# A change to a kernel

A Trainium2 kernel in raw Bass. Each change is traced through the code before it is run; then its result is given, and at the end why.

## The inputs

From the reference program:

~~~python
kernel_name = 'mk_flamingo_gated_d1_seqx_r4_16dc65'
~~~

The reference program's inputs, by name, type and shape:

~~~text
x: float32 [8, 256, 512]
ctx_2048: float32 [8, 256, 512]
mask_SxS2_bc0: bool [256, 256]
mask_BxS2_bk0: bool [8, 256]
g_xattn: float32 [1]
g_ffn: float32 [1]
L0_xattn_Wq: float32 [512, 512]
L0_xattn_bq: float32 [512]
L0_xattn_Wk: float32 [128, 512]
L0_xattn_bk: float32 [128]
L0_xattn_Wv: float32 [128, 512]
L0_xattn_bv: float32 [128]
L0_xattn_Wo: float32 [512, 512]
L0_xattn_bo: float32 [512]
L0_ffn_gate_w: float32 [512, 1536]
L0_ffn_up_w: float32 [512, 1536]
L0_ffn_down_w: float32 [1536, 512]
L0_ffn_gate_scale: float32 [1536]
L0_ffn_up_scale: float32 [1536]
L0_ffn_down_scale: float32 [512]
~~~

## The kernel

This version passes the check below. Parts that the changes do not touch are left out, as marked.

~~~python
import concourse.bass as bass
from concourse import mybir
from contextlib import ExitStack
NB, L, D = 8, 256, 512
H, G, HD = 32, 8, 16
HPG = H // G
F = 1536
P = 128
TT = L // P
KT = D // P
FT = F // P
PAIRS = H // 2
KV = G * HD
SX = 4.0
SWQK = 16.0
SWVO = 256.0
SQK = SX * SWQK
SSC = SQK * SQK * 4.0
SM = 2048.0
SA = 64.0
SF = 64.0
BIG = 1.0e30
STEPS = 32
SUMS_AT = 2
WHEN = {
    ("load_c", 0): -62, ("cT", 0): -60, ("cT", 1): -58, ("k", 0): -56, ("put_k", 0): -55, ("get_k", 0): -31,
    ("load_x", 0): -62, ("stats1", 0): -60, ("power", 0): -59, ("shift1", 0): -59, ("norm1", 0): -51,
    ("xT", 0): -50, ("xT", 1): -44, ("q", 0): -38, ("q", 1): -36, ("put_q", 0): -34, ("get_q", 0): -31,
    ("v", 0): -30, ("pad_row", 0): -30, ("padc", 0): -2,
    ("mrow", 0): -5, ("rows", 0): -4, ("mrow", 1): 11, ("rows", 1): 12,
    ("gather", 0): 19, ("den", 0): 35, ("gather", 1): 35, ("recip", 0): 39, ("load_xb", 0): 18, ("add_bo", 0): 21,
    ("spread", 0): 42, ("split_att", 0): 43, ("spread", 1): 44, ("split_att", 1): 45,
    ("out", 0): 48, ("out", 1): 50, ("power", 1): 51, ("shift2", 0): 51, ("norm2", 0): 53,
    ("x2T", 0): 54, ("x2T", 1): 56,
    **{("gu", c): 59 + 2 * c for c in range(FT)}, **{("fuse", c): 60 + 2 * c for c in range(FT)},
    **{("fsplit", c): 62 + 2 * c for c in range(FT)},
    ("down_a", 0): 83, ("down_b", 0): 85, ("down_a", 1): 87, ("down_b", 1): 89,
    ("add_y", 0): 86, ("store", 0): 87, ("add_y", 1): 90, ("store", 1): 91,
}
ROWS_AT = ((WHEN["mrow", 1] - SUMS_AT) // 4, (WHEN["mrow", 0] + STEPS - SUMS_AT) // 4)
CHAINS = {
    "a": [("cT", 0), ("cT", 1), ("k", 0), ("xT", 0), ("xT", 1), ("q", 0), ("q", 1), ("v", 0)],
    "b": [("spread", 0), ("spread", 1), ("out", 0), ("out", 1), ("x2T", 0), ("x2T", 1)],
    "c": [("gu", c) for c in range(FT)] + [("down", 0), ("down", 1)],
}
A_USES, B_USES, C_USES = (len(chain) for chain in CHAINS.values())
A_HIGH = A_USES - 1
A_PLACE = {piece: n + 1 for n, piece in enumerate(CHAINS["a"])}
BANK = {
    **{piece: 0 for chain in "ab" for piece in CHAINS[chain]},
    **{piece: 1 + n % 2 for n, piece in enumerate(CHAINS["c"])},
}
SETUP = ["Wk", "columns", "Wq0", "Wq1", "Wq2", "Wq3", "Wv", "mask", "Wo0", "Wo1", "Wo2", "Wo3"]
SETUP_AT = {0: (0, 2), 5: (2, 6), 22: (6, 8), 28: (8, 12)}
GATES_AT = 24
RING = 4
def bank_waits(piece, b):
    when = {**WHEN, ("down", 0): WHEN["down_a", 0], ("down", 1): WHEN["down_a", 1]}
    lines, counts = list(when), {}
    for name, chain in CHAINS.items():
        last = []
# ... lines 62 to 71 left out
def past(eng, sem, count):
    if not isinstance(count, int) or count > 0:
        eng.wait_ge(sem, count)
def place(j):
    at = L * (2 * (j % 2) + j // 2)
    return slice(at, at + L)
def there(r, off):
    return not isinstance(r, int) or 0 <= r + off < NB
def xattn_ffn(nc, x, ctx, mask_qk, mask_pad, g_att, g_ffn, Wq, bq, Wk, bk, Wv, bv, Wo, bo,
              gate_w, up_w, down_w, gate_s, up_s, down_s, ident_in, spread_in, out):
    f32, f16, f8, u8 = mybir.dt.float32, mybir.dt.float16, mybir.dt.float8e4, mybir.dt.uint8
    ALU, ACT, AX = mybir.AluOpType, mybir.ActivationFunctionType, mybir.AxisListType
    es = ExitStack()
    with es:
        def sb(name, shape, dt):
            return es.enter_context(nc.sbuf_tensor(name, shape, dt))
        def sem(name):
            return es.enter_context(nc.semaphore(name))
# ... lines 90 to 94 left out
        ident, spread = sb("ident", [P, P], f32), sb("spread", [2 * H, KT, P], f16)
# ... lines 96 to 109 left out
        xin, xn = sb("xin", [P, TT, D], f32), sb("xn", [P, TT, D], f32)
        cin = sb("cin", [P, TT, D], f32)
        xh, xl = sb("xh", [P, KT, L], f16), sb("xl", [P, KT, L], f16)
        ch, cl = sb("ch", [P, KT, L], f16), sb("cl", [P, KT, L], f16)
        qh, ql = sb("qh", [P, KT, L], f16), sb("ql", [P, KT, L], f16)
        kh, kl = sb("kh", [P, L], f16), sb("kl", [P, L], f16)
        qs = [sb(f"qs{i}", [P, PAIRS, L], f16) for i in range(2)]
        ks = [sb(f"ks{i}", [P, G, L], f16) for i in range(2)]
        va = [sb(f"va{i}", [P, TT, G, 32], f32) for i in range(2)]
        mq = [sb(f"mq{i}", [P, TT, L], f32) for i in range(2)]
        padrow = sb("padrow", [P, L], f32)
        padc = [sb(f"padc{i}", [P, TT], f32) for i in range(2)]
        mx, junk = sb("mx", [P, TT, H], f32), sb("junk", [P, 2 * HPG, L], mybir.dt.bfloat16)
        nm_h, nm_l = sb("nm_h", [H // 2, L], f16), sb("nm_l", [H // 2, L], f16)
        ws = sb("ws", [P, 4, HPG, L], f32)
        un = sb("un", [P, G, L], f32)
        att_u, att, den, rden = sb("att_u", [P, KT, L], f32), sb("att", [P, KT, L], f32), sb("den", [H, L], f32), sb("rden", [H, L], f32)
        rd = sb("rd", [2 * H, L], f16)
        at_h, at_l = sb("at_h", [P, KT, L], f16), sb("at_l", [P, KT, L], f16)
        xb, x2n = sb("xb", [P, TT, D], f32), sb("x2n", [P, TT, D], f32)
        x2 = [sb(f"x2_{i}", [P, TT, D], f32) for i in range(2)]
        h2_h, h2_l = sb("h2_h", [P, KT, L], f16), sb("h2_l", [P, KT, L], f16)
        th, ga = sb("th", [P, RING, L], f32), sb("ga", [P, RING, L], f32)
# ... lines 133 to 145 left out
        sc = [es.enter_context(nc.psum_tensor(f"sc{i}", [P, 2 * D], f32)) for i in range(2)]
        av = es.enter_context(nc.psum_tensor("av", [P, D], f32))
        work = [es.enter_context(nc.psum_tensor(f"work{i}", [P, D], f32)) for i in range(3)]
        q_dram = nc.dram_tensor("q_scratch", [2, D, L], f16, kind="Internal").ap()
        k_dram = nc.dram_tensor("k_scratch", [2, KV, L], f16, kind="Internal").ap()
# ... lines 151 to 154 left out
        ld_x, ld_c, ld_xb = sem("ld_x"), sem("ld_c"), sem("ld_xb")
# ... lines 156 to 159 left out
        a_ready, a_high, a_free = sem("a_ready"), sem("a_high"), sem("a_free")
        b_ready, b_free = sem("b_ready"), sem("b_free")
        c_ready, c_free = sem("c_ready"), sem("c_free")
        stats = [sem("stats1"), sem("stats2")]
# ... lines 164 to 166 left out
        shift = [sem("shift1"), sem("shift2")]
        normed = [sem("normed1"), sem("normed2")]
# ... lines 169 to 171 left out
        exp_done, av_ready, un_ready = sem("exp_done"), sem("av_ready"), sem("un_ready")
        mr_ready, mr_high, mr_free, mr_in = sem("mr_ready"), sem("mr_high"), sem("mr_free"), sem("mr_in")
# ... lines 174 to 183 left out
        x_v = x.rearrange("b (t p) f -> b p t f", p=P)
        c_v = ctx.rearrange("b (t p) f -> b p t f", p=P)
# ... lines 186 to 190 left out
        def iterations(eng, steps):
            for r in (-2, -1, 0, 1):
                steps(r, r % 2)
            with eng.Fori(1, 3) as j:
                for odd in (0, 1):
                    steps(2 * j + odd, odd)
            for r in (6, 7, 8, 9):
                steps(r, r % 2)
        def pieces(r, par, step):
            for (name, n), at in WHEN.items():
                if at % STEPS == step and there(r, -(at // STEPS)):
                    yield name, n, r - at // STEPS, (par - at // STEPS) % 2
        def m_unit(r, step):
            u, k = step // 4, step % 4
            if k > 1:
                return None
            off, g = (0, 5 + u) if u < 3 else (1, u - 3)
            return (off, g, k) if there(r, off) else None
        def weight(name):
            if name in ("Wk", "Wv"):
                return (wk_h[:, :, :], wk_l[:, :, :], SWQK) if name == "Wk" else (wv_h[:, :, :], wv_l[:, :, :], SWVO)
            k = int(name[2])
            return (wq_h[:, k, :], wq_l[:, k, :], SWQK) if name[1] == "q" else (wo_h[:, k, :], wo_l[:, k, :], SWVO)
        block = es.enter_context(nc.Block())
        @block.sync
        def _(sp):
            def passed(s, n):
                past(sp, s, n)
                if not isinstance(n, int):
                    sp.sem_inc(sp_passed, 1)
            sp.dma_start(ident[:, :], ident_in).then_inc(ld_ident, 16)
            sp.dma_start(st_k[:, :], Wk).then_inc(ld_wk, 16)
            sp.dma_start(cin[:, :, :], c_v[0]).then_inc(ld_c, 16)
            sp.dma_start(padc_u8[:, :], mask_pad.rearrange("b (t p) -> (b t) p", p=P)).then_inc(ld_cols, 16)
            sp.dma_start(rows_in[row_bq:row_bk, :], bq.rearrange("(t p) -> t p", p=P)).then_inc(ld_cols, 16)
            sp.dma_start(rows_in[row_bk:row_gs, :], bk.rearrange("(t p) -> t p", p=P)).then_inc(ld_cols, 16)
            sp.dma_start(rows_in[row_gs:row_us, :], gate_s.rearrange("(t p) -> t p", p=P)).then_inc(ld_cols, 16)
            sp.dma_start(rows_in[row_us:row_us + FT, :], up_s.rearrange("(t p) -> t p", p=P)).then_inc(ld_cols, 16)
            sp.dma_start(xin[:, :, :], x_v[0]).then_inc(ld_x, 16)
            sp.dma_start(st_q[:, :, :], Wq.rearrange("(t p) i -> p t i", p=P)).then_inc(ld_wq, 16)
            sp.dma_start(st_v[:, :], Wv).then_inc(ld_wv, 16)
# ... lines 232 to 234 left out
            sp.dma_start(tg[:, 1:2], g_ffn.partition_broadcast(P)).then_inc(ld_small, 16)
            sp.dma_start(spread[:, :, :], spread_in).then_inc(ld_small, 16)
            sp.dma_start(tgbo[:, :], bo.partition_broadcast(P)).then_inc(ld_small, 16)
            sp.dma_start(dsb[:, :], down_s.partition_broadcast(P)).then_inc(ld_small, 16)
# ... lines 239 to 242 left out
                sp.sem_inc(stored[t], 16)
            def slab(s):
                sp.wait_ge(f8_done, s - 1)
                dst = st_f[s % 2][:, :]
                if s >= 2 * KT:
                    dst = dst.rearrange("p (c n) -> p c n", c=3)
                sp.dma_start(dst, slabs[s][0]).then_inc(ld_f[s % 2], 16)
            def steps(r, par):
                for step in range(STEPS):
                    if isinstance(r, int) and r == -2 and step == 20:
                        sp.wait_ge(set_ready, 6)
                        sp.dma_start(st_q[:, :, :], Wo.rearrange("(t p) i -> p t i", p=P)).then_inc(ld_wo, 16)
                    for name, n, b, odd in pieces(r, par, step):
                        first = isinstance(b, int) and b == 0
                        if name == "load_x" and not first:
                            passed(normed[0], 2 * b)
                            sp.dma_start(xin[:, :, :], x_v[b]).then_inc(ld_x, 16)
                        if name == "load_c" and not first:
                            passed(a_ready, A_USES * (b - 1) + A_PLACE["cT", 1])
                            sp.dma_start(cin[:, :, :], c_v[b]).then_inc(ld_c, 16)
                        if name == "load_xb":
                            passed(b_free, B_USES * (b - 1) + 4)
                            sp.dma_start(xb[:, :, :], x_v[b]).then_inc(ld_xb, 16)
                        if name == "put_q":
                            passed(a_free, A_USES * b + A_PLACE["q", 1])
# ... lines 268 to 294 left out
                        if name == "rows":
                            passed(mr_free, 2 * b + n + 1)
                            for v, rows in ((0, nm_h), (1, nm_l)):
                                for hf in range(2):
                                    row = 64 * hf + 3 * HD + v
                                    sp.dma_start(qs[odd][row:row + 1, 8 * n:8 * n + 8, :],
                                                 rows[8 * hf:8 * hf + 8, :]).then_inc(mr_in, 16)
                        if name == "den":
                            passed(un_ready, 8 * (b + 1))
# ... lines 304 to 327 left out
        def _(pool):
            def passed(s, n):
                past(pool, s, n)
                if not isinstance(n, int):
                    pool.sem_inc(pool_passed, 1)
# ... lines 333 to 338 left out
            for i in range(2):
                last = pool.memset(ks[i][:, :, :], SM).then_inc(sm_rows, 1)
            pool.wait_ge(consts_pool, 1)
            def power(which, count):
                passed(vareps[which], count)
                pool.tensor_tensor(rs[which][:, :], ve[which][:, :], mhalf[:, :], ALU.pow).then_inc(rstd[which], 1)
            def pad_row(b, p_):
                if isinstance(b, int) and b == 0:
                    pool.wait_ge(ld_rows, 16)
                    pool.wait_ge(masks_f, 2)
                passed(mq_ready, 2 * b)
                pool.tensor_copy(padrow[:, :], padr_u8[:, b, :]).then_inc(mq_sum, 1)
                passed(mq_sum, 2 * b + 1)
                pool.tensor_scalar(padrow[:, :], padrow[:, :], -BIG, None, ALU.mult).then_inc(mq_sum, 1)
                passed(mq_sum, 2 * b + 2)
                passed(m_free, 16 * (b - 1))
                for t in range(TT):
                    pool.tensor_tensor(mq[p_][:, t, :], mask_q[:, t, :], padrow[:, :], ALU.add).then_inc(mq_ready, 1)
            def steps(r, par):
                for step in range(STEPS):
                    for name, n, b, odd in pieces(r, par, step):
                        if name == "pad_row":
                            pad_row(b, odd)
                        if name == "power":
                            power(n, b + 1)
                        if name == "fuse":
                            passed(c_free, C_USES * b + n + 1)
                            passed(fl_ready, FT * b + n + 1)
                            pool.tensor_tensor(ff[:, n % RING, :], ga[:, n % RING, :], up[:, n % RING, :],
                                               ALU.mult).then_inc(ff_done, 1)
                        if name == "fsplit":
                            split_low(b, n)
                        if name == "split_att":
                            passed(at_high, 2 * b + n + 1)
                            pool.tensor_tensor(at_l[:, 2 * n:2 * n + 2, :], att[:, 2 * n:2 * n + 2, :],
                                               at_h[:, 2 * n:2 * n + 2, :], ALU.subtract).then_inc(at_ready, 1)
                        if name == "add_y":
                            passed(c_free, C_USES * b + FT + n + 1)
                            pool.tensor_tensor(yt[:, n, :], yt[:, n, :], x2[odd][:, n, :], ALU.add).then_inc(y_ready, 1)
                        if name == "add_bo":
                            if isinstance(b, int) and b == 0:
                                pool.wait_ge(gates_ready, 1)
                            passed(ld_xb, 16 * (b + 1))
                            for t in range(TT):
                                last = pool.tensor_tensor(xb[:, t, :], xb[:, t, :], tgbo[:, :], ALU.add)
                            last.then_inc(xb_ready, 1)
                        if name == "padc":
                            if isinstance(b, int) and b == 0:
                                pool.wait_ge(columns_ready, 1)
                            passed(t_free, 16 * (b - 1))
                            cols = (padc_all[:, TT * b:TT * b + TT] if isinstance(b, int) else
                                    padc_all[:, bass.ds(TT * b, TT)])
                            pool.tensor_copy(padc[odd][:, :], cols).then_inc(padc_ready, 1)
            def split_low(b, c):
                passed(ff_high, FT * b + c + 1)
                if c == 0:
                    passed(c_ready, C_USES * b)
                pool.tensor_tensor(f_l[:, c, :], ff[:, c % RING, :], f_h[:, c, :], ALU.subtract).then_inc(fl_ready, 1)
            iterations(pool, steps)
        @block.scalar
        def _(act):
            def set_up(first, behind):
                for n in range(first, behind):
                    bank = sc[n % 4 // 2][:, D * (n % 2):D * (n % 2) + D]
                    if SETUP[n][0] == "W":
                        w_h, _, scale = weight(SETUP[n])
                        act.wait_ge(set_ready, n + 1)
                        act.activation(w_h, bank, ACT.Copy, scale=scale).then_inc(set_high, 1)
            def to_f8(s):
                act.wait_ge(ld_f[s % 2], 16 * (s // 2 + 1))
                src = st_f[s % 2][:, :]
                if s >= 2 * KT:
                    src = src.rearrange("p (c n) -> p c n", c=3)
                act.activation(slabs[s][1], src, ACT.Copy, saturate=False).then_inc(f8_done, 1)
            def steps(r, par):
                for step in range(STEPS):
                    u = step // 4
                    if isinstance(r, int) and r == -2 and step in SETUP_AT:
                        set_up(*SETUP_AT[step])
                    if isinstance(r, int) and r == -2 and step == GATES_AT:
                        act.wait_ge(ld_small, 96)
                        act.activation(tg[:, :], tg[:, :], ACT.Tanh).then_inc(tanh_g, 1)
                    if step == SUMS_AT and there(r, -1):
                        sums(r - 1, 7)
                    if step % 4 == SUMS_AT and u and there(r, 0):
                        sums(r, u - 1)
                    for name, n, b, odd in pieces(r, par, step):
                        if name == "norm1":
                            past(act, shift[0], b + 1)
                            past(act, a_ready, A_USES * (b - 1) + A_PLACE["xT", 1])
                            for t in range(TT):
                                act.activation(xn[:, t, :], xin[:, t, :], ACT.Identity, bias=nb_[0][:, t:t + 1],
                                               scale=rs[0][:, t:t + 1]).then_inc(normed[0], 1)
                        if name == "norm2":
                            past(act, shift[1], b + 1)
                            past(act, b_ready, B_USES * (b - 1) + 6)
                            for t in range(TT):
                                act.activation(x2n[:, t, :], x2[odd][:, t, :], ACT.Identity, bias=nb_[1][:, t:t + 1],
                                               scale=rs[1][:, t:t + 1]).then_inc(normed[1], 1)
                        if name == "xT":
                            act.wait_ge(a_ready, A_USES * b + A_PLACE[name, n])
                            act.activation(xh[:, 2 * n:2 * n + 2, :], work[BANK[name, n]][:, :].rearrange("p (k l) -> p k l", k=2), ACT.Copy).then_inc(a_high, 1)
                        if name == "q":
                            act.wait_ge(a_ready, A_USES * b + A_PLACE[name, n])
                            past(act, q_out, 32 * b)
                            act.activation(qh[:, 2 * n, :], work[BANK[name, n]][:, 0:L], ACT.Identity, bias=bq_c[:, 2 * n:2 * n + 1])
                            act.activation(qh[:, 2 * n + 1, :], work[BANK[name, n]][:, L:2 * L], ACT.Identity,
                                           bias=bq_c[:, 2 * n + 1:2 * n + 2]).then_inc(a_high, 1)
                        if name == "cT":
                            act.wait_ge(a_ready, A_USES * b + A_PLACE[name, n])
                            act.activation(ch[:, 2 * n:2 * n + 2, :], work[BANK[name, n]][:, :].rearrange("p (k l) -> p k l", k=2), ACT.Copy,
                                           scale=SX).then_inc(a_high, 1)
                        if name == "k":
                            if isinstance(b, int) and b == 0:
                                act.wait_ge(set_free, 2)
                            act.wait_ge(a_ready, A_USES * b + A_PLACE[name, n])
                            past(act, k_out, 32 * b)
                            act.activation(kh[:, :], work[BANK[name, n]][:, 0:L], ACT.Identity, bias=bk_c[:, :]).then_inc(a_high, 1)
                        if name == "mrow":
                            act.wait_ge(mr_ready, 2 * b + n + 1)
                            past(act, mr_in, 64 * (2 * b + n))
                            act.activation(nm_h[:, :], av[0:H // 2, 0:L], ACT.Copy, scale=-1.0 / SM).then_inc(mr_high, 1)
                        if name == "split_att":
                            act.wait_ge(b_free, B_USES * b + n + 1)
                            past(act, b_ready, B_USES * (b - 1) + 4)
                            act.activation(at_h[:, 2 * n:2 * n + 2, :], att[:, 2 * n:2 * n + 2, :], ACT.Copy).then_inc(at_high, 1)
                        if name == "x2T":
                            act.wait_ge(b_ready, B_USES * b + n + 5)
                            past(act, c_ready, C_USES * (b - 1) + FT)
                            act.activation(h2_h[:, 2 * n:2 * n + 2, :], work[BANK[name, n]][:, :].rearrange("p (k l) -> p k l", k=2), ACT.Copy).then_inc(x2_high, 1)
                        if name == "gu":
                            act.wait_ge(c_ready, C_USES * b + n + 1)
                            act.wait_ge(ff_done, FT * b + n + 1)
                            act.activation(up[:, n % RING, :], work[BANK[name, n]][:, L:2 * L], ACT.Copy,
                                           scale=fuse_s[:, n:n + 1])
                            act.activation(th[:, n % RING, :], work[BANK[name, n]][:, 0:L], ACT.Tanh,
                                           scale=tanh_s[:, n:n + 1]).then_inc(tanh_done, 1)
                        if name == "fsplit":
                            split_high(b, n)
                    if step % 4 > 1 and there(r, 0):
                        n = 16 * r + 2 * u + step % 4 - 1
                        act.wait_ge(t_free, n)
                        unit = 2 * (u % 2) + step % 4 - 2
                        act.activation(ws[:, unit, :, :], ws[:, unit, :, :], ACT.Exp, scale=1.0 / SSC).then_inc(exp_done, 1)
                    if isinstance(r, int) and (r == -1 or r == 0 and step < 16) and step % 4 == 3:
                        s = step // 4 + (0 if r == -1 else 8)
                        if s < len(slabs):
                            to_f8(s)
            def split_high(b, c):
                act.wait_ge(ff_done, RING + FT * b + c + 1)
                if c == 0:
                    past(act, c_ready, C_USES * b)
                act.activation(f_h[:, c, :], ff[:, c % RING, :], ACT.Copy).then_inc(ff_high, 1)
            def sums(b, g):
                act.wait_ge(av_ready, 8 * b + g + 1)
                past(act, att_in[g // 4], 128 * b)
                past(act, den_in, 64 * b)
                act.activation(un[:, g, :], av[:, 0:L], ACT.Copy).then_inc(un_ready, 1)
            iterations(act, steps)
        @block.vector
        def _(dve):
            def passed(s, n):
                past(dve, s, n)
                if not isinstance(n, int):
                    dve.sem_inc(dve_passed, 1)
            def gates():
                dve.wait_ge(tanh_g, 1)
                dve.tensor_scalar(tgbo[:, :], tgbo[:, :], tg[:, 0:1], None, ALU.mult)
                dve.tensor_scalar(tgo[:, :], tg[:, 0:1], 1.0 / (SWVO * SA), None, ALU.mult)
                dve.tensor_scalar(dsb[:, :], dsb[:, :], tg[:, 1:2], 1.0 / SF, ALU.mult, ALU.mult).then_inc(gates_ready, 1)
# ... lines 509 to 532 left out
            dve.wait_ge(ld_cols, 80)
            dve.tensor_copy(rows_in[0:NB * TT, :], padc_u8[:, :]).then_inc(rows_f, 1)
            def tile_stats(which, b, t, src):
                dve.bn_stats(bst[which][:, t, :], src[:, t, :]).then_inc(stats[which], 1)
            def piece(name, n, b, odd):
# ... lines 538 to 542 left out
                if name in ("shift1", "shift2"):
                    i = int(name[-1]) - 1
                    dve.wait_ge(rstd[i], b + 1)
                    dve.scalar_tensor_tensor(out=nb_[i][:, :], in0=mv[i][:, :, 0], scalar=-1.0, in1=rs[i][:, :],
                                             op0=ALU.mult, op1=ALU.mult).then_inc(shift[i], 1)
                if name == "xT":
                    dve.wait_ge(a_high, A_HIGH * b + A_PLACE[name, n])
                    dve.tensor_tensor(xl[:, 2 * n:2 * n + 2, :], work[BANK[name, n]][:, :].rearrange("p (k l) -> p k l", k=2),
                                      xh[:, 2 * n:2 * n + 2, :], ALU.subtract).then_inc(a_free, 1)
                if name == "q":
                    dve.wait_ge(a_high, A_HIGH * b + A_PLACE[name, n])
                    dve.scalar_tensor_tensor(out=ql[:, 2 * n, :], in0=work[BANK[name, n]][:, 0:L], scalar=bq_c[:, 2 * n:2 * n + 1],
                                             in1=qh[:, 2 * n, :], op0=ALU.add, op1=ALU.subtract)
                    dve.scalar_tensor_tensor(out=ql[:, 2 * n + 1, :], in0=work[BANK[name, n]][:, L:2 * L], scalar=bq_c[:, 2 * n + 1:2 * n + 2],
                                             in1=qh[:, 2 * n + 1, :], op0=ALU.add, op1=ALU.subtract).then_inc(a_free, 1)
                if name == "cT":
                    dve.wait_ge(a_high, A_HIGH * b + A_PLACE[name, n])
                    dve.scalar_tensor_tensor(out=cl[:, 2 * n:2 * n + 2, :], in0=work[BANK[name, n]][:, :].rearrange("p (k l) -> p k l", k=2),
                                             scalar=SX, in1=ch[:, 2 * n:2 * n + 2, :], op0=ALU.mult,
                                             op1=ALU.subtract).then_inc(a_free, 1)
                if name == "k":
                    dve.wait_ge(a_high, A_HIGH * b + A_PLACE[name, n])
                    dve.scalar_tensor_tensor(out=kl[:, :], in0=work[BANK[name, n]][:, 0:L], scalar=bk_c[:, :],
                                             in1=kh[:, :], op0=ALU.add, op1=ALU.subtract).then_inc(a_free, 1)
                if name == "v":
                    dve.wait_ge(a_ready, A_USES * b + A_PLACE[name, n])
                    if isinstance(b, int) and b < 2:
                        dve.wait_ge(consts_pool, 1)
                    past(dve, av_ready, 8 * (b - 1))
                    for t in range(TT):
                        last = dve.scalar_tensor_tensor(
                            out=va[odd][:, t, :, 0:HD],
                            in0=work[BANK[name, n]][:, KV * t:KV * (t + 1)].rearrange("p (g d) -> p g d", d=HD),
                            scalar=1.0 / (SX * SWVO), in1=bv_b[:, :].rearrange("p (g d) -> p g d", d=HD),
                            op0=ALU.mult, op1=ALU.add)
                    last.then_inc(a_free, 1)
                if name == "mrow":
                    dve.wait_ge(mr_high, 2 * b + n + 1)
                    dve.scalar_tensor_tensor(out=nm_l[:, :], in0=av[0:H // 2, 0:L], scalar=-1.0 / SM, in1=nm_h[:, :],
                                             op0=ALU.mult, op1=ALU.subtract).then_inc(mr_free, 1)
                if name == "recip":
                    dve.wait_ge(den_in, 64 * (b + 1))
                    dve.reciprocal(rden[:, :], den[:, :]).then_inc(recip_done, 1)
                    dve.wait_ge(recip_done, b + 1)
                    past(dve, b_ready, B_USES * (b - 1) + 2)
                    dve.tensor_scalar(rd[0:H, :], rden[:, :], SA, None, ALU.mult).then_inc(rd_high, 1)
                    dve.wait_ge(rd_high, b + 1)
                    dve.scalar_tensor_tensor(out=rd[H:2 * H, :], in0=rden[:, :], scalar=SA, in1=rd[0:H, :], op0=ALU.mult,
                                             op1=ALU.subtract).then_inc(rd_ready, 1)
                if name == "spread":
                    dve.wait_ge(b_ready, B_USES * b + n + 1)
                    dve.wait_ge(att_in[n], 128 * (b + 1))
                    dve.tensor_tensor(att[:, 2 * n:2 * n + 2, :], work[BANK[name, n]][:, :].rearrange("p (k l) -> p k l", k=2),
                                      att_u[:, 2 * n:2 * n + 2, :], ALU.mult).then_inc(b_free, 1)
                if name == "out":
                    dve.wait_ge(b_ready, B_USES * b + n + 3)
                    dve.wait_ge(xb_ready, b + 1)
                    past(dve, y_ready, 2 * (b - 1))
                    dve.scalar_tensor_tensor(out=x2[odd][:, n, :], in0=work[BANK[name, n]][:, :], scalar=tgo[:, :], in1=xb[:, n, :],
                                             op0=ALU.mult, op1=ALU.add).then_inc(b_free, 1)
                    dve.wait_ge(b_free, B_USES * b + n + 3)
                    tile_stats(1, b, n, x2[odd])
                    if n == 1:
                        variance(1, b)
                if name == "x2T":
                    dve.wait_ge(x2_high, 2 * b + n + 1)
                    dve.tensor_tensor(h2_l[:, 2 * n:2 * n + 2, :], work[BANK[name, n]][:, :].rearrange("p (k l) -> p k l", k=2),
                                      h2_h[:, 2 * n:2 * n + 2, :], ALU.subtract).then_inc(b_free, 1)
                if name == "gu":
                    dve.wait_ge(tanh_done, FT * b + n + 1)
                    dve.wait_ge(ff_done, FT * b + n + 1)
                    dve.scalar_tensor_tensor(out=ga[:, n % RING, :], in0=th[:, n % RING, :], scalar=1.0,
                                             in1=work[BANK[name, n]][:, 0:L], op0=ALU.add,
                                             op1=ALU.mult).then_inc(c_free, 1)
                if name == "down_b":
                    dve.wait_ge(c_ready, C_USES * b + FT + n + 1)
                    dve.wait_ge(stored[n], 16 * (b + 1))
                    dve.tensor_tensor(yt[:, n, :], work[BANK["down", n]][:, :], dsb[:, :], ALU.mult).then_inc(c_free, 1)
            def variance(which, b):
                passed(stats[which], 2 * (b + 1))
                for t in range(TT):
                    last = dve.bn_aggr(mv[which][:, t, :], bst[which][:, t, :])
                last.then_inc(bnagg[which], 1)
                dve.wait_ge(bnagg[which], b + 1)
                dve.tensor_scalar(ve[which][:, :], mv[which][:, :, 1], 1e-5, 1.0 / (SX * SX), ALU.add,
                                  ALU.mult).then_inc(vareps[which], 1)
            def steps(r, par):
                for step in range(STEPS):
                    u, k = step // 4, step % 4
                    unit = m_unit(r, step)
                    if unit is not None:
                        off, g, t = unit
                        b, p_ = r + off, (par if off == 0 else 1 - par)
                        past(dve, mq_ready, 2 * (b + 1))
                        past(dve, m_free, 16 * b + 2 * g + t - 1)
                        passed(m_ready, 16 * b + 2 * g + t + 1)
                        for j in range(HPG):
                            pair, hf = 2 * g + j // 2, j % 2
                            col = 16 * (g // 4) + 8 * hf + pair % 8
                            last = dve.tensor_tensor_reduce(junk[:, HPG * t + j, :], sc[k][:, place(j)], mq[p_][:, t, :], 1.0,
                                                            -3.4e38, ALU.add, ALU.max, mx[:, t, col:col + 1])
                        last.then_inc(m_free, 1)
                    if k > 1 and there(r, 0):
                        kt = k - 2
                        past(dve, padc_ready, r + 1)
                        dve.wait_ge(t_ready, 16 * r + 2 * u + kt + 1)
                        past(dve, av_ready, 8 * r + u - 1)
                        dve.scalar_tensor_tensor(
                            out=ws[:, 2 * (u % 2) + kt, :, :], in0=sc[kt][:, :].rearrange("p (j l) -> p j l", j=HPG),
                            scalar=padc[par][:, kt:kt + 1], in1=mask_k[:, kt:kt + 1, :].broadcast_to([P, HPG, L]),
                            op0=ALU.add, op1=ALU.add).then_inc(t_free, 1)
                    late = pieces(r, par, step - 1) if step else pieces(r - 1, 1 - par, STEPS - 1)
                    for name, n, b, odd in late:
                        piece(name, n, b, odd)
                    if isinstance(r, int) and r == -2:
                        if step == 14:
                            dve.wait_ge(ld_mask, 16)
                            dve.tensor_copy(mask_f[:, :, :], mask_u8[:, :, :]).then_inc(masks_f, 1)
                            dve.wait_ge(masks_f, 1)
                        if step in SETUP_AT:
                            set_up(*SETUP_AT[step])
                        if step == GATES_AT:
                            gates()
            iterations(dve, steps)
        @block.tensor
        def _(pe):
            mm = pe.matmul
            THREE = lambda wh, wl, dh, dl: ((wh, dh), (wh, dl), (wl, dh))
# ... lines 671 to 698 left out
            def work_bank(piece, b):
                for chain, count in bank_waits(piece, b).items():
                    past(pe, {"a": a_free, "b": b_free, "c": c_free}[chain], count)
                return work[BANK[piece]]
            def maxima(b, g, t, p_, k):
                if g == 0 and t == 0:
                    pe.wait_ge(qs_in, 96 * (b + 1))
                    pe.wait_ge(ks_in, 96 * (b + 1))
                    if isinstance(b, int) and b == 0:
                        pe.wait_ge(set_free, len(SETUP))
                past(pe, m_free, 16 * b + 2 * g - 1 + t)
                past(pe, t_free, 16 * (b - 1) + 2 * (g + 2) + t + 1 if g < 6 else 16 * b + 2 * (g - 6) + t + 1)
                for j in range(HPG):
                    pair, at = 2 * g + j // 2, 64 * (j % 2)
                    last = mm(sc[k][:, place(j)], qs[p_][at:at + 3 * HD, pair, t * P:(t + 1) * P],
                              ks[p_][at:at + 3 * HD, g, :], start=True, stop=True)
                last.then_inc(m_ready, 1)
            def scores(b, g, kt, p_):
                if g in (0, 4) and kt == 0:
                    pe.wait_ge(mr_in, 64 * (2 * b + g // 4 + 1))
                past(pe, t_free, 16 * b + 2 * g + kt - 1)
                done = 16 * b + 2 * (g + 5) + kt + 1
                past(pe, m_free, min(done, 16 * NB) if isinstance(done, int) else done)
                for j in range(HPG):
                    pair, at = 2 * g + j // 2, 64 * (j % 2)
                    last = mm(sc[kt][:, place(j)], ks[p_][at:at + 3 * HD + 2, g, kt * P:(kt + 1) * P],
                              qs[p_][at:at + 3 * HD + 2, pair, :], start=True, stop=True)
                last.then_inc(t_ready, 1)
            def weighted(b, g, p_):
                pe.wait_ge(exp_done, 16 * b + 2 * g + 2)
                past(pe, un_ready, 8 * b + g)
                rows = 2 * b + (1 if g < ROWS_AT[0] else 2 if g < ROWS_AT[1] else 3)
                past(pe, mr_free, min(rows, 2 * NB) if isinstance(rows, int) else rows)
                for kt in range(TT):
                    for j in range(HPG):
                        last = mm(av[32 * j:32 * (j + 1), 0:L], va[p_][:, kt, g, :],
                                  ws[:, 2 * (g % 2) + kt, 2 * (j % 2) + j // 2, :],
                                  start=kt == 0, stop=kt == TT - 1)
                last.then_inc(av_ready, 1)
            def piece(name, n, b):
                if name == "xT":
                    if n == 0:
                        pe.wait_ge(normed[0], 2 * (b + 1))
                    bank = work_bank((name, n), b)
                    for i in range(2):
                        for t in range(TT):
                            last = pe.transpose(bank[:, L * i + P * t:L * i + P * (t + 1)],
                                                xn[:, t, (2 * n + i) * P:(2 * n + i + 1) * P], ident[:, :])
                    last.then_inc(a_ready, 1)
                if name == "q":
                    if isinstance(b, int) and b == 0 and n == 0:
                        pe.wait_ge(set_free, 6)
                    bank = work_bank((name, n), b)
                    for i in range(2):
                        cols = slice((2 * n + i) * P, (2 * n + i + 1) * P)
                        for k in range(KT):
                            for s, (w, d) in enumerate(THREE(wq_h, wq_l, xh, xl)):
                                last = mm(bank[:, L * i:L * (i + 1)], w[:, k, cols], d[:, k, :], start=k == 0 and s == 0,
                                          stop=k == KT - 1 and s == 2)
                    last.then_inc(a_ready, 1)
                if name == "cT":
                    if n == 0:
                        pe.wait_ge(ld_c, 16 * (b + 1))
                    bank = work_bank((name, n), b)
                    for i in range(2):
                        for t in range(TT):
                            last = pe.transpose(bank[:, L * i + P * t:L * i + P * (t + 1)],
                                                cin[:, t, (2 * n + i) * P:(2 * n + i + 1) * P], ident[:, :])
                    last.then_inc(a_ready, 1)
                if name == "k":
                    if isinstance(b, int) and b == 0:
                        pe.wait_ge(set_free, 1)
                    bank = work_bank((name, n), b)
                    for k in range(KT):
                        for s, (w, d) in enumerate(THREE(wk_h, wk_l, ch, cl)):
                            last = mm(bank[:, 0:L], w[:, k, :], d[:, k, :], start=k == 0 and s == 0,
                                      stop=k == KT - 1 and s == 2)
                    last.then_inc(a_ready, 1)
                if name == "v":
                    if isinstance(b, int) and b == 0:
                        pe.wait_ge(set_free, 7)
                    bank = work_bank((name, n), b)
                    for t in range(TT):
                        for k in range(KT):
                            for s, (w, d) in enumerate(THREE(wv_h, wv_l, ch, cl)):
                                last = mm(bank[:, KV * t:KV * (t + 1)], d[:, k, t * P:(t + 1) * P], w[:, k, :],
                                          start=k == 0 and s == 0, stop=k == KT - 1 and s == 2)
                    last.then_inc(a_ready, 1)
                if name == "mrow":
                    pe.wait_ge(m_free, 16 * b + 8 * (n + 1))
# ... lines 789 to 808 left out
                if name == "x2T":
                    if n == 0:
                        pe.wait_ge(normed[1], 2 * (b + 1))
                    bank = work_bank((name, n), b)
                    for i in range(2):
# ... lines 814 to 831 left out
                if name in ("down_a", "down_b"):
                    half = name == "down_b"
                    bank = work[BANK["down", n]] if half else work_bank(("down", n), b)
                    if n == 0:
                        pe.wait_ge(fl_ready, RING + FT * b + (FT if half else FT // 2))
                    if not isinstance(b, int):
                        pe.sem_inc(pe_passed, 1)
# ... lines 839 to 844 left out
            def steps(r, par):
                for step in range(STEPS):
                    u, k = step // 4, step % 4
                    if isinstance(r, int) and r == -2 and step in SETUP_AT:
                        set_up(*SETUP_AT[step])
                    unit = m_unit(r, step)
                    if unit is not None:
                        off, g, t = unit
                        maxima(r + off, g, t, par if off == 0 else 1 - par, k)
                    if k > 1 and there(r, 0):
                        scores(r, u, k - 2, par)
                    if step == SUMS_AT and there(r, -1):
                        weighted(r - 1, 7, 1 - par)
                    if k == SUMS_AT and u and there(r, 0):
                        weighted(r, u - 1, par)
                    for name, n, b, odd in pieces(r, par, step):
                        piece(name, n, b)
            iterations(pe, steps)
_INS = ["x", "ctx_2048", "mask_SxS2_bc0", "mask_BxS2_bk0", "g_xattn", "g_ffn", "L0_xattn_Wq", "L0_xattn_bq",
        "L0_xattn_Wk", "L0_xattn_bk", "L0_xattn_Wv", "L0_xattn_bv", "L0_xattn_Wo", "L0_xattn_bo", "L0_ffn_gate_w",
        "L0_ffn_up_w", "L0_ffn_down_w", "L0_ffn_gate_scale", "L0_ffn_up_scale", "L0_ffn_down_scale"]
def kernel(**inputs):
    import numpy as np
    import concourse.bacc as bacc
# ... lines 869 to 871 left out
    to = np.zeros((2, H, KT, P), np.float16)
# ... lines 873 to 877 left out
    for name in _INS + list(consts):
# ... lines 879 to 882 left out
        args.append(nc.dram_tensor(f"in_{name}", a.shape, mybir.dt.from_np(a.dtype), kind="ExternalInput").ap())
    args.append(nc.dram_tensor("out_x", (NB, L, D), mybir.dt.float32, kind="ExternalOutput").ap())
# ... lines 885 to 888 left out
~~~

## The check

Each version is built for the chip and then run in the instruction-level simulator with its race detector on. The run must end, and the outputs must be finite and agree with the reference within bounds. A version can fail by a data race, a semaphore race, a deadlock, NaN or inf, wrong values, a read of memory that it has not written, or a refusal by the build. The simulator fills memory that was never written with NaN and refuses most reads of bytes that still belong to an earlier tile.

## Change 1, to the kernel above

~~~diff
--- before.py
+++ after.py
@@ -21,23 +21,9 @@
 SF = 64.0
 BIG = 1.0e30
 STEPS = 32
-SUMS_AT = 2
-WHEN = {
-    ("load_c", 0): -62, ("cT", 0): -60, ("cT", 1): -58, ("k", 0): -56, ("put_k", 0): -55, ("get_k", 0): -31,
-    ("load_x", 0): -62, ("stats1", 0): -60, ("power", 0): -59, ("shift1", 0): -59, ("norm1", 0): -51,
-    ("xT", 0): -50, ("xT", 1): -44, ("q", 0): -38, ("q", 1): -36, ("put_q", 0): -34, ("get_q", 0): -31,
-    ("v", 0): -30, ("pad_row", 0): -30, ("padc", 0): -2,
-    ("mrow", 0): -5, ("rows", 0): -4, ("mrow", 1): 11, ("rows", 1): 12,
-    ("gather", 0): 19, ("den", 0): 35, ("gather", 1): 35, ("recip", 0): 39, ("load_xb", 0): 18, ("add_bo", 0): 21,
-    ("spread", 0): 42, ("split_att", 0): 43, ("spread", 1): 44, ("split_att", 1): 45,
-    ("out", 0): 48, ("out", 1): 50, ("power", 1): 51, ("shift2", 0): 51, ("norm2", 0): 53,
-    ("x2T", 0): 54, ("x2T", 1): 56,
-    **{("gu", c): 59 + 2 * c for c in range(FT)}, **{("fuse", c): 60 + 2 * c for c in range(FT)},
-    **{("fsplit", c): 62 + 2 * c for c in range(FT)},
-    ("down_a", 0): 83, ("down_b", 0): 85, ("down_a", 1): 87, ("down_b", 1): 89,
-    ("add_y", 0): 86, ("store", 0): 87, ("add_y", 1): 90, ("store", 1): 91,
-}
-ROWS_AT = ((WHEN["mrow", 1] - SUMS_AT) // 4, (WHEN["mrow", 0] + STEPS - SUMS_AT) // 4)
+SUMS_AT = (1, 2)
+WHEN = {('load_c', 0): -64, ('load_x', 0): -64, ('cT', 0): -60, ('cT', 1): -56, ('k', 0): -53, ('put_k', 0): -51, ('get_k', 0): -31, ('stats1', 0): -60, ('power', 0): -59, ('shift1', 0): -59, ('norm1', 0): -51, ('xT', 0): -50, ('xT', 1): -44, ('q', 0): -38, ('q', 1): -36, ('put_q', 0): -34, ('get_q', 0): -31, ('v', 0): -30, ('pad_row', 0): -30, ('padc', 0): -2, ('mrow', 0): -5, ('rows', 0): -4, ('mrow', 1): 11, ('rows', 1): 12, ('gather', 0): 19, ('den', 0): 35, ('gather', 1): 35, ('recip', 0): 38, ('load_xb', 0): 18, ('add_bo', 0): 21, ('spread', 0): 42, ('split_att', 0): 43, ('spread', 1): 44, ('split_att', 1): 45, ('out', 0): 48, ('out', 1): 50, ('power', 1): 51, ('shift2', 0): 51, ('norm2', 0): 53, ('x2T', 0): 54, ('x2T', 1): 56, ('gu', 0): 59, ('gu', 1): 61, ('gu', 2): 63, ('gu', 3): 65, ('gu', 4): 67, ('gu', 5): 69, ('gu', 6): 71, ('gu', 7): 73, ('gu', 8): 75, ('gu', 9): 77, ('gu', 10): 79, ('gu', 11): 81, ('fuse', 0): 60, ('fuse', 1): 62, ('fuse', 2): 64, ('fuse', 3): 66, ('fuse', 4): 68, ('fuse', 5): 70, ('fuse', 6): 72, ('fuse', 7): 74, ('fuse', 8): 76, ('fuse', 9): 78, ('fuse', 10): 80, ('fuse', 11): 82, ('fsplit', 0): 62, ('fsplit', 1): 64, ('fsplit', 2): 66, ('fsplit', 3): 68, ('fsplit', 4): 70, ('fsplit', 5): 72, ('fsplit', 6): 74, ('fsplit', 7): 76, ('fsplit', 8): 78, ('fsplit', 9): 80, ('fsplit', 10): 82, ('fsplit', 11): 84, ('down_a', 0): 83, ('down_b', 0): 87, ('down_a', 1): 85, ('down_b', 1): 89, ('add_y', 0): 88, ('store', 0): 89, ('add_y', 1): 90, ('store', 1): 91}
+ROWS_AT = ((WHEN["mrow", 1] - SUMS_AT[1]) // 4, (WHEN["mrow", 0] + STEPS - SUMS_AT[1]) // 4)
 CHAINS = {
     "a": [("cT", 0), ("cT", 1), ("k", 0), ("xT", 0), ("xT", 1), ("q", 0), ("q", 1), ("v", 0)],
     "b": [("spread", 0), ("spread", 1), ("out", 0), ("out", 1), ("x2T", 0), ("x2T", 1)],
@@ -49,6 +35,7 @@
 BANK = {
     **{piece: 0 for chain in "ab" for piece in CHAINS[chain]},
     **{piece: 1 + n % 2 for n, piece in enumerate(CHAINS["c"])},
+    ('k', 0): 2,
 }
 SETUP = ["Wk", "columns", "Wq0", "Wq1", "Wq2", "Wq3", "Wv", "mask", "Wo0", "Wo1", "Wo2", "Wo3"]
 SETUP_AT = {0: (0, 2), 5: (2, 6), 22: (6, 8), 28: (8, 12)}
@@ -120,6 +107,7 @@
         padrow = sb("padrow", [P, L], f32)
         padc = [sb(f"padc{i}", [P, TT], f32) for i in range(2)]
         mx, junk = sb("mx", [P, TT, H], f32), sb("junk", [P, 2 * HPG, L], mybir.dt.bfloat16)
+        nm = sb("nm", [H // 2, L], f32)
         nm_h, nm_l = sb("nm_h", [H // 2, L], f16), sb("nm_l", [H // 2, L], f16)
         ws = sb("ws", [P, 4, HPG, L], f32)
         un = sb("un", [P, G, L], f32)
@@ -249,11 +237,16 @@
                 sp.dma_start(dst, slabs[s][0]).then_inc(ld_f[s % 2], 16)
             def steps(r, par):
                 for step in range(STEPS):
+                    if isinstance(r, int) and r == -2 and step == 8:
+                        sp.wait_ge(a_ready, A_PLACE["cT", 1])
+                        sp.dma_start(cin[:, :, :], c_v[1]).then_inc(ld_c, 16)
                     if isinstance(r, int) and r == -2 and step == 20:
+                        sp.wait_ge(normed[0], 2)
+                        sp.dma_start(xin[:, :, :], x_v[1]).then_inc(ld_x, 16)
                         sp.wait_ge(set_ready, 6)
                         sp.dma_start(st_q[:, :, :], Wo.rearrange("(t p) i -> p t i", p=P)).then_inc(ld_wo, 16)
                     for name, n, b, odd in pieces(r, par, step):
-                        first = isinstance(b, int) and b == 0
+                        first = isinstance(b, int) and b < 2
                         if name == "load_x" and not first:
                             passed(normed[0], 2 * b)
                             sp.dma_start(xin[:, :, :], x_v[b]).then_inc(ld_x, 16)
@@ -368,6 +361,9 @@
                                                ALU.mult).then_inc(ff_done, 1)
                         if name == "fsplit":
                             split_low(b, n)
+                        if name == "mrow":
+                            passed(mr_high, 2 * b + n + 1)
+                            pool.tensor_tensor(nm_l[:, :], nm[:, :], nm_h[:, :], ALU.subtract).then_inc(mr_free, 1)
                         if name == "split_att":
                             passed(at_high, 2 * b + n + 1)
                             pool.tensor_tensor(at_l[:, 2 * n:2 * n + 2, :], att[:, 2 * n:2 * n + 2, :],
@@ -418,9 +414,9 @@
                     if isinstance(r, int) and r == -2 and step == GATES_AT:
                         act.wait_ge(ld_small, 96)
                         act.activation(tg[:, :], tg[:, :], ACT.Tanh).then_inc(tanh_g, 1)
-                    if step == SUMS_AT and there(r, -1):
+                    if step == SUMS_AT[1] and there(r, -1):
                         sums(r - 1, 7)
-                    if step % 4 == SUMS_AT and u and there(r, 0):
+                    if step % 4 == SUMS_AT[1] and u and there(r, 0):
                         sums(r, u - 1)
                     for name, n, b, odd in pieces(r, par, step):
                         if name == "norm1":
@@ -457,6 +453,7 @@
                         if name == "mrow":
                             act.wait_ge(mr_ready, 2 * b + n + 1)
                             past(act, mr_in, 64 * (2 * b + n))
+                            act.activation(nm[:, :], av[0:H // 2, 0:L], ACT.Copy, scale=-1.0 / SM)
                             act.activation(nm_h[:, :], av[0:H // 2, 0:L], ACT.Copy, scale=-1.0 / SM).then_inc(mr_high, 1)
                         if name == "split_att":
                             act.wait_ge(b_free, B_USES * b + n + 1)
@@ -576,10 +573,6 @@
                             scalar=1.0 / (SX * SWVO), in1=bv_b[:, :].rearrange("p (g d) -> p g d", d=HD),
                             op0=ALU.mult, op1=ALU.add)
                     last.then_inc(a_free, 1)
-                if name == "mrow":
-                    dve.wait_ge(mr_high, 2 * b + n + 1)
-                    dve.scalar_tensor_tensor(out=nm_l[:, :], in0=av[0:H // 2, 0:L], scalar=-1.0 / SM, in1=nm_h[:, :],
-                                             op0=ALU.mult, op1=ALU.subtract).then_inc(mr_free, 1)
                 if name == "recip":
                     dve.wait_ge(den_in, 64 * (b + 1))
                     dve.reciprocal(rden[:, :], den[:, :]).then_inc(recip_done, 1)
@@ -724,17 +717,17 @@
                     last = mm(sc[kt][:, place(j)], ks[p_][at:at + 3 * HD + 2, g, kt * P:(kt + 1) * P],
                               qs[p_][at:at + 3 * HD + 2, pair, :], start=True, stop=True)
                 last.then_inc(t_ready, 1)
-            def weighted(b, g, p_):
-                pe.wait_ge(exp_done, 16 * b + 2 * g + 2)
-                past(pe, un_ready, 8 * b + g)
-                rows = 2 * b + (1 if g < ROWS_AT[0] else 2 if g < ROWS_AT[1] else 3)
-                past(pe, mr_free, min(rows, 2 * NB) if isinstance(rows, int) else rows)
-                for kt in range(TT):
-                    for j in range(HPG):
-                        last = mm(av[32 * j:32 * (j + 1), 0:L], va[p_][:, kt, g, :],
-                                  ws[:, 2 * (g % 2) + kt, 2 * (j % 2) + j // 2, :],
-                                  start=kt == 0, stop=kt == TT - 1)
-                last.then_inc(av_ready, 1)
+            def weighted(b, g, kt, p_):
+                pe.wait_ge(exp_done, 16 * b + 2 * g + kt + 1)
+                if kt == 0:
+                    past(pe, un_ready, 8 * b + g)
+                    rows = 2 * b + (1 if g < ROWS_AT[0] else 2 if g < ROWS_AT[1] else 3)
+                    past(pe, mr_high, min(rows, 2 * NB) if isinstance(rows, int) else rows)
+                for j in range(HPG):
+                    last = mm(av[32 * j:32 * (j + 1), 0:L], va[p_][:, kt, g, :],
+                              ws[:, 2 * (g % 2) + kt, 2 * (j % 2) + j // 2, :], start=kt == 0, stop=kt == TT - 1)
+                if kt == TT - 1:
+                    last.then_inc(av_ready, 1)
             def piece(name, n, b):
                 if name == "xT":
                     if n == 0:
@@ -853,10 +846,10 @@
                         maxima(r + off, g, t, par if off == 0 else 1 - par, k)
                     if k > 1 and there(r, 0):
                         scores(r, u, k - 2, par)
-                    if step == SUMS_AT and there(r, -1):
-                        weighted(r - 1, 7, 1 - par)
-                    if k == SUMS_AT and u and there(r, 0):
-                        weighted(r, u - 1, par)
+                    if k in SUMS_AT and u == 0 and there(r, -1):
+                        weighted(r - 1, 7, SUMS_AT.index(k), 1 - par)
+                    if k in SUMS_AT and u > 0 and there(r, 0):
+                        weighted(r, u - 1, SUMS_AT.index(k), par)
                     for name, n, b, odd in pieces(r, par, step):
                         piece(name, n, b)
             iterations(pe, steps)
~~~

### Trace

1. The diff, in order.
- `WHEN`: `load_c` and `load_x` move to -64, `cT` 1 to -56, `k` to -53, `put_k` to -51, `recip` to 38, `down_a` 1 to 85, `down_b` 0 to 87, `add_y` 0 to 88 and `store` 0 to 89. `SUMS_AT` becomes (1, 2).
- `BANK[('k', 0)]` goes from 0 to 2, shared with the odd `gu` and `down` 1.
- New SBUF tensor `nm`, [16, 256] f32.
- SP: batch 1 loads of `cin` and `xin` are issued in r = -2, and `first` becomes `b < 2`.
- Pool gets an `mrow` piece; ACT writes `nm` and `nm_h`; DVE loses `mrow`.
- PE: `weighted` is split by kt, waiting `mr_high` instead of `mr_free`.

2. Loads. -64 gives offset -2, step 0, so b = r+2. For r = -2 and -1 the branch is skipped; batch 0 comes from the prologue and batch 1 from the explicit lines, each once. `cin` for batch 1 waits `a_ready` >= 2, both batch 0 transposes, which themselves waited `ld_c` >= 16, so only one load is in flight. `xin` waits `normed[0]` >= 2; ACT reads `xin` after `shift`, which follows the DVE statistics, so both readers are finished. At r = 0, b = 2 waits `a_ready` >= 10 and `normed` >= 4. The counts reach 16(b+1) each time.

3. Can SP stall for ever there? At r = -2 step 8 it waits on PE's `cT` 1, also step 8; the weight loads for set-up step 5 (2, 6) were issued in the SP prologue. At step 20 it waits on `norm1`, ACT step 13, which needs `shift1` and `power` of step 5. `put_k` is at step 13 and waits on `k` of step 11. No later SP issue appears among the printed prerequisites.

4. Chain a order is -60, -56, -53, -50, -44, -38, -36, -30, the same as `CHAINS["a"]`, so `A_PLACE` holds: `k` is 3. `a_high` stays at seven per batch. `cT` of the next batch falls at -28, after `v` at -30. ACT writes `ch` only after `a_ready` 8b+1, which implies `v` of the previous batch has read it.

5. Bank 2. `k` runs at step 11 with b = r+2. Bank 2 users by step: gu3 1, gu5 5, gu7 9, gu9 13, gu11 17, down 21 to 25, gu1 29. So `k` lies between gu7 and gu9, and never inside the open `down` 1 group. The waits needed are `c_free` for gu7 of batch b-4 (at b = 4: 8), and for gu9 of batch B, `a_free` 8(B+4)+3. At B = 4 that is 67 against a total of 64: does it hang? `bank_waits` is partly left out. In bank 0 the passing schedule has `out` 0 of B = 7 at r = 8, whose slot predecessor in chain a would be a batch that does not exist, so that function has to limit such counts for the old kernel to end. A limit of 64 needs `v` of batch 7, PE r = 6 step 2, before gu9 at r = 6 step 13. That order is satisfiable. The generality of the function across chains cannot be read in full; it loops over all `CHAINS`.

6. Bank 0 steps are now v 2, cT 4 and 8, spread 10 and 12, xT 14 and 20, out 16 and 18, x2T 22 and 24, q 26 and 28. There are no ties, and the old relative order remains apart from `k` leaving.

7. Down pieces: down_a0 83 in bank 1, down_a1 85 in bank 2, down_b0 87, down_b1 89. Two groups are open at once but in different banks. The Trainium skill's page "PSUM — Partial Sum Buffer" limits the clearing by a group's first matmul to its own bank, so neither loses its partial. The last bank 2 user, gu11 at 81, precedes down_a1. The `fl_ready` waits are for n == 0; down_a1 follows down_a0 and down_b1 follows down_b0. Completion order stays 0 then 1, so `c_ready` places FT+1 and FT+2 hold. gu0 of the next batch is at 91. `add_y` 0 at 88 needs DVE's `down_b` 0, done late at 88; `store` 0 follows at 89.

8. `weighted`. For g it runs at steps 4g+5 (kt 0) and 4g+6 (kt 1). exp of (g, 0) gives `exp_done` 16b+2g+1, exactly the awaited count; (g, 1) gives +2. For b = 0, g = 0: 1 and 2; g = 3: 7 and 8; b = 7, g = 7: 127 and 128. Does anything else write `av` between? `mrow` falls on steps 11 and 27, k = 3, outside the pair. Start flags are per 32-partition quadrant j, in the same issue order as before. ws is overwritten by DVE after `av_ready` 8r+u-1, incremented only at kt 1, so both reads are covered.

9. `ROWS_AT` is still (2, 6). Now kt 0 is one step earlier: g = 2 at 13 follows mrow 1 at 11, g = 1 at 9 precedes it; g = 6 at 29 follows 27, g = 5 at 25 precedes. For g = 6 the count 2b+3 equals mrow 0 of b+1; b = 7 is capped at 16. Right.

10. `mr_high` as the permission to overwrite `av`: both remaining readers are ACT, the increment is on the second. The skill's TensorE page gives ACT strict FIFO, and the increment fires on completion of the second; the first is ahead in the same pipeline. DVE no longer reads `av`, so no reader is missed.

11. Pool `mrow`: reads `nm` and `nm_h` after `mr_high` 2b+n+1; both were written by ACT. Before ACT overwrites `nm`, it waits `mr_in` 64(2b+n); those DMAs followed `mr_free` 2b+n, the Pool increment. So `nm` and `nm_l` are both protected. Operands are SBUF only, legal for GpSimd; partitions 0 to 15 belong to one core. f32 minus f16 into f16 matches `split_att` in form, and scaling by a power of two keeps the value.

12. What did DVE's removed `mr_high` wait also protect? `mx`, read by PE's `mrow`. DVE rewrites columns of g = 0 for b+1 at step 12, waiting `m_ready` of a PE maxima issued after mrow 1 at step 11; the matmuls complete in program order. g = 4 of b+1 at step 28 is likewise after 27. This closes without the removed wait. PE's own `mrow` lines are partly left out.

13. Pool stall cycle? At step 11 Pool waits for ACT's `mrow`, which precedes ACT's `split_att` and gu8. ACT at step 10 needs fuse 6, Pool step 8. DVE's unit feeding `m_free` 16b+16 is at step 9. At step 27 `mrow` precedes gu0 in ACT. No cycle. `recip` at 38 needs `den` at 35, issued by SP already.

14. Space: `nm` adds 1 KiB per partition. Many allocations are left out, so the total cannot be formed; the hidden weights leave some doubt.

15. Forecast: no fault follows from the printed lines. The riskiest new access is `k` in bank 2 among the chain c pieces, closed by `work_bank` through `past(pe, {"a": a_free, "b": b_free, "c": c_free}[chain], count)` as far as the left-out counts are general. Next is `nm`, closed by `past(act, mr_in, 64 * (2 * b + n))`. A pass is expected.

Verdict before the run: it passes the check (chance of passing: 85 in 100).

### Result

The version read memory that it had not written, or went out of bounds.

~~~text
RuntimeError: Attempt to read data for sbuf tensor cl (id: 44) accessed memory that's uninitialized
~~~

## Trying a fix

The message says that bytes of `cl` were read before anything wrote them; it names neither engine nor batch. DVE writes `cl` in its two `cT` pieces, each ending in `.then_inc(a_free, 1)`. PE's `k` reads all four slices through `THREE(wk_h, wk_l, ch, cl)`, with no wait of its own on DVE. While `k` was in bank 0 behind `cT` 1, its bank wait most likely brought `a_free` to 8b+2, which also covered the data. The line `('k', 0): 2,` makes it wait for bank 2's users instead, so in batch 0 PE can reach `k` before DVE finishes `cl`. A repair must supply that data order: `a_free` >= 8b+2, before the first matmul. It covers `ch` too, since DVE waits for `a_high`. Waiting in `k` keeps the new bank. `v` and `q` stay in bank 0 behind later chain pieces and need nothing.

~~~diff
--- before.py
+++ after.py
@@ -762,4 +762,5 @@
                     if isinstance(b, int) and b == 0:
                         pe.wait_ge(set_free, 1)
+                    pe.wait_ge(a_free, A_USES * b + A_PLACE["cT", 1])
                     bank = work_bank((name, n), b)
                     for k in range(KT):
~~~

`a_free` rises once per chain a piece, in DVE order, so 8b+2 means both halves of `cl` are written. DVE reaches `cT` 1 at step 9, and PE waits at step 11 for work it issued by step 8, so no cycle appears. The wait adds no space. The remaining risk is the left-out `bank_waits` for chains a and c sharing bank 2, and a fault in the `nm` or `weighted` changes that this stop hid. Chance of passing: 85 in 100.

The patched version passed the check.

The pass confirms that the missing order was DVE's writes of `cl` before PE's `k`; the patched version was not run on a chip. The added wait cures the fault and keeps `k` in bank 2. It gives up only a start of `k` before its operands are complete. "with no wait of its own on DVE" may be too broad: batch 0 has `pe.wait_ge(set_free, 1)`, whose increment is not printed. What the old bank wait counted is a guess at the left-out `bank_waits`, marked as likely.

## Why change 1 failed

The rule that decides is that a wait for a bank's last users orders only the work that the awaited counts imply; an operand made by other work needs an order of its own. It comes from the code: `cT` 1 was the user of bank 0 before `k`, so its reuse likely protected the operands as well. The Trainium skill's architecture page states that engines run in parallel and are ordered only by semaphores, so a chip could be harmed too, multiplying stale or foreign bytes (not run).

The trace in hindsight. Step 5 went wrong. It tested `k` in bank 2 only as a question of bank reuse: "The waits needed are `c_free` for gu7 of batch b-4 (at b = 4: 8), and for gu9 of batch B, `a_free` 8(B+4)+3." It assumed that `work_bank` guarded nothing but the bank. Step 6 then noted only "`k` leaving" bank 0, and step 15 named this access the riskiest and closed it by the same bank wait.

No step asked what makes PE wait for `ch` and `cl` before `k` reads them. The printed `k` branch on PE has one explicit wait, on `set_free`, and the `cT` branch on DVE signals only `a_free`. Setting these beside `('k', 0): 2` shows the lost order, provided that `work_bank` waits only for the users of the bank asked for. The lines of `bank_waits` that decide this are left out, but the pass of the patched version, which adds one explicit wait, fits it. The step numbers for `cT` 1 (8) and `k` (11) order only issue on PE. The recounted figures of steps 7 to 9 hold.

To carry over. When a piece moves to another PSUM bank, list every operand it reads whose producer was awaited only through reuse of the old bank, and find a wait that still orders each one; one wait may cover several, also through a later count of the same semaphore.
